# A change to a kernel

A Trainium2 kernel in Tile. Each change is traced through the code before it is run; then its result is given, and at the end why.

## The inputs

From the reference program:

~~~python
kernel_name = 'mk_conv_attn_hybrid_d2_conv_nchw256_f14e14'
~~~

The reference program's inputs, by name, type and shape:

~~~text
x: float32 [1, 256, 64, 64]
L0_conv_Wq: float32 [256, 256]
L0_conv_Wk: float32 [256, 256]
L0_conv_Wv: float32 [256, 256]
L0_conv_Wout: float32 [256, 768]
L0_conv_bout: float32 [256]
L1_attn_w_qkv: float32 [256, 768]
L1_attn_b_qkv: float32 [768]
L1_attn_w_out: float32 [256, 256]
L1_attn_b_out: float32 [256]
L1_ffn_Wr: float32 [256, 8]
L1_ffn_br: float32 [8]
L1_ffn_ln_g: float32 [8, 256]
L1_ffn_ln_b: float32 [8, 256]
L1_ffn_W1: float32 [8, 256, 1024]
L1_ffn_b1: float32 [8, 1024]
L1_ffn_W2: float32 [8, 1024, 256]
L1_ffn_b2: float32 [8, 256]
~~~

## The kernel

This version passes the check below. Parts that the changes do not touch are left out, as marked.

~~~python
from contextlib import ExitStack, nullcontext
import numpy as np
import concourse.bass as bass
import concourse.tile as tile
from concourse import mybir
from concourse._compat import with_exitstack
F32 = mybir.dt.float32
BF16 = mybir.dt.bfloat16
I32 = mybir.dt.int32
AF = mybir.ActivationFunctionType
ALU = mybir.AluOpType
AX = mybir.AxisListType
# ... lines 13 to 16 left out
N = 4096
NT = N // P
CH = 512
NCH = N // CH
IMG = 64
SW = 8
BH = 16
NB = IMG // BH
CELL = SW * SW
D = 32
GRP = 8
REACH = (4, 2, 1)
NW = len(REACH)
NE = 8
HID = 1024
SLOT = 256
# ... lines 33 to 42 left out
_MCELLS = [2 * r + 2 for r in REACH]
_MCELL0 = [sum(_MCELLS[:i]) for i in range(NW)]
_PARTS = {
    "": {"ident": P, "head": 4},
    "c": {"group": P, "xmask": 3 * SW, "ymask": SW * sum(_MCELLS), "ycut": 2 * SW},
    "k": {"sums": NCH // 4 * NW * D, "before8": CH, "sides": NB * (SW + IMG + 1)},
    "m": {"rank": NE, "iota": P, "before": P, "ones": P, "number": 1, "high": 2 * NT, "base": EARLY, "spare_early": 2 * EARLY, "spare": NU, "steps": N // SLOT, "unit": 3 * (NU - USUAL), "zero": 2 * NE},
# ... lines 50 to 55 left out
def constants():
# ... lines 57 to 61 left out
    a, b, c = p[:, None] % SW, p[:, None] // SW, np.arange(SW)[None, :]
    out[:, _AT["xmask"]] = np.concatenate([a >= 0 * c, a >= c, a < c], 1)
    rel = [np.arange(-SW * r, SW * r + BH)[None, :] for r in REACH]
    ys = [(b >= y - SW * r) & (b < y + SW * r) for r, y in zip(REACH, rel)]
    out[:, _AT["ymask"]] = np.concatenate(ys, 1)
    out[:, _AT["ycut"]] = np.concatenate([b % SW < c, b % SW >= c], 1)
# ... lines 68 to 70 left out
    y, c = np.divmod(np.arange(CH)[None, :], SW)
    out[:, _AT["before8"]] = (b < y) & (a < c)
    c, y = np.arange(SW)[None, :], np.arange(IMG + 1)[None, :]
    out[:, _AT["sides"]] = np.concatenate(
        [np.concatenate([(a < c) & (b >= 0), BH * m + b < y], 1) for m in range(NB)], 1
# ... lines 76 to 85 left out
    steps = SLOT * np.arange(N // SLOT)
    out[:, _AT["steps"]] = steps + np.minimum(steps, THIRD)
# ... lines 88 to 91 left out
def tile_conv_attn_hybrid(ctx: ExitStack, tc: tile.TileContext, a: dict, out: bass.AP):
# ... lines 93 to 134 left out
    less = keep.tile([P, NB], F32, name="less")
# ... lines 136 to 144 left out
    def first_root():
        nc.vector.tensor_scalar(norm1.rstd[:, :NB], norm1.var[:, :NB], 1.0 / C, 1e-5, op0=ALU.mult, op1=ALU.add)
        nc.vector.tensor_scalar_mul(norm1.var[:, :NB], norm1.var[:, :NB], 1.0 / C)
        nc.scalar.sqrt(norm1.rstd[:, :NB], norm1.rstd[:, :NB])
    def first_scales():
        norm1.end(0, NB)
        nc.vector.tensor_mul(less, less, norm1.rstd[:, :NB])
# ... lines 152 to 155 left out
    ahead = [lambda: None] + [lambda i=i: first_mean(i) for i in range(NB)]
    ahead += [lambda i=i: first_square(i) for i in range(NB)]
    ahead += [first_root, first_scales]
    ahead += [lambda i=i: first_applied(i) for i in range(NB)]
# ... lines 160 to 179 left out
    def behind(*stages):
        chains.append(list(stages))
# ... lines 182 to 195 left out
    with ExitStack() as phase:
        wts = phase.enter_context(tc.tile_pool(name="c_wts", bufs=1))
        ncell = sum(_MCELLS)
        mask = wts.tile([P, 2, ncell, CELL], F32, name="mask")
        mask0 = wts.tile([P, _MCELLS[-1], CELL], F32, name="mask0")
        ycut = wts.tile([P, 2, CELL], F32, name="ycut")
# ... lines 202 to 215 left out
        with (
            tc.tile_pool(name="c_x", bufs=1) as small,
            psum("c_ps0", 2) as ps,
        ):
# ... lines 220 to 222 left out
            def masks(to, ys, n, kind):
                xm = cst["xmask"][:, SW * kind : SW * (kind + 1)]
                nc.gpsimd.tensor_mul(
                    to.rearrange("p n (y c) -> p (n y) c", c=SW),
                    ys.unsqueeze(2).to_broadcast([P, SW * n, SW]),
                    xm.unsqueeze(1).to_broadcast([P, SW * n, SW]),
                )
            for kind in range(2):
                masks(mask[:, kind], cst["ymask"], ncell, kind + 1)
            masks(mask0, cst["ymask"][:, SW * _MCELL0[-1] :], _MCELLS[-1], 0)
# ... lines 233 to 265 left out
            for i in range(0, NCH, 2):
                for k in range(KC):
                    nc.vector.tensor_scalar(
                        act[:, k].rearrange("p (i y c) -> p y i c", y=IMG, c=SW)[:, :, i : i + 2, :],
                        x[:, k].rearrange("p (y i c) -> p y i c", y=IMG, c=SW)[:, :, i : i + 2, :],
# ... lines 271 to 275 left out
        rows = big.tile([P, NB, C // D, 4 * IMG], F32, tag="qk", name="rows")
        for b in range(NB):
            for q in range(4):
                nc.sync.dma_start(
                    rows[D * q : D * (q + 1), b],
                    a["x"].rearrange("(j c) (b q f) -> b q c j f", c=D, b=NB, q=4)[b, q],
# ... lines 282 to 286 left out
        def residual(b):
            for i in range(NCH):
                last = nc.vector.transpose(
                    t[:, NB * i + b, :C].rearrange("p (j c) -> p j c", c=D),
                    rows[:, b].rearrange("p j (y i c) -> p j y i c", y=4, c=SW)[:, :, :, i, :],
# ... lines 292 to 294 left out
        def prepare(g, w3, prep, ps):
# ... lines 296 to 302 left out
            st = prep.tile([P, NCH, SW, D], F32, tag="st", name="st", bufs=2)
            cells = []
            def sum_cells(part):
                if part % 2 == 0:
                    cells.append(two_banks())
                sp = cells[-1]
                for i in range(NT // 4 * part, NT // 4 * (part + 1)):
                    for u in range(2):
                        us = slice(CELL * u, CELL * (u + 1))
# ... lines 312 to 321 left out
                if part % 2:
                    some = slice(NCH // 2 * (part // 2), NCH // 2 * (part // 2 + 1))
                    for u in range(2):
                        with tc.issue_after(rooted.ins):
                            nc.scalar.copy(
                                st[:, some].rearrange("p i (m u) f -> p i m u f", u=2)[:, :, :, u, :],
                                sp[:, u, :].rearrange("p (i m f) -> p i m f", m=NB, f=D),
                            )
            ss = prep.tile([P, 4 * NT], F32, name="ss")
            for i4 in range(0, NT, 4):
# ... lines 332 to 349 left out
                nc.vector.tensor_reduce(ss[:, 4 * i4 : 4 * (i4 + 4)], heads(sq[:, at, :]), AX.X, ALU.add)
# ... lines 351 to 374 left out
            def near():
# ... lines 376 to 378 left out
                for i in range(1, SW):
                    nc.vector.tensor_add(st[:, :, i], st[:, :, i], st[:, :, i - 1])
                    yield
                def boxes(to, src, r, axis):
                    along = (lambda z, s: z[:, s]) if axis == 0 else (lambda z, s: z[:, :, s])
                    cut = lambda n: [P, n, SW, D] if axis == 0 else [P, SW, n, D]
                    last = lambda n: along(src, slice(SW - 1, SW)).to_broadcast(cut(n))
                    nc.scalar.copy(along(to, slice(0, r)), along(src, slice(r - 1, 2 * r - 1)))
                    n = SW + 1 - 2 * r
                    if n > 0:
                        nc.vector.tensor_sub(
                            along(to, slice(r, r + n)),
                            along(src, slice(2 * r - 1, SW)),
# ... lines 392 to 394 left out
                    nc.vector.tensor_sub(
                        along(to, slice(r + n, SW)), last(SW - r - n), along(src, slice(n, SW - r))
                    )
                for r in REACH[:2]:
                    half = prep.tile([P, NCH, SW, D], F32, tag="st", name="half", bufs=2)
# ... lines 400 to 403 left out
            ssum = {r: big.tile([P, NCH, SW, D], F32, tag=f"ssum{r}", name=f"ssum{r}") for r in REACH[:2]}
            steps = near()
            area = prep.tile([P, NCH, IMG + 1, SW], F32, tag="area", name="area")
# ... lines 407 to 409 left out
            for ix in range(NCH):
                pr = two_banks()
                for m in range(NB):
                    lhsT = kt[:, NB * ix + m, :]
                    nc.tensor.matmul(
                        pr[:, 0, P * m :], lhsT, ck["before8"][:, : CH - P * m], start=m == 0, stop=m == NB - 1
                    )
                    n = SW + IMG + 1
                    nc.tensor.matmul(
                        pr[:, 1, :n], lhsT, ck["sides"][:, n * m : n * (m + 1)], start=m == 0, stop=m == NB - 1
                    )
                left = side.unsqueeze(2).to_broadcast([P, IMG + 1, SW])
                with nullcontext() if ix else tc.issue_after(unit_v.ins):
                    nc.vector.tensor_add(
                        area[:, ix, :IMG, :], pr[:, 0, :].rearrange("p (y c) -> p y c", c=SW), left[:, :IMG]
                    )
                nc.vector.tensor_add(area[:, ix, IMG, :], pr[:, 1, :SW], left[:, IMG])
                upto = new_side()
                add = nc.vector.tensor_add(upto, pr[:, 1, SW:n], side)
                side, latest = upto, add
                if ix in (1, 2):
                    sum_cells(ix + 1)
                if not g and 1 <= ix <= NB:
                    with tc.issue_after(latest.ins):
                        residual(ix - 1)
                for _ in range(3 if ix > 1 else 0):
                    next(steps, None)
            for _ in steps:
# ... lines 438 to 445 left out
            for w, r in enumerate(REACH):
                h = SW * r
                tall = big.tile([P, NCH, IMG, SW], F32, tag="raw", name="tall")
# ... lines 449 to 464 left out
                y_c = lambda z: z.rearrange("p (y c) -> p y c", c=SW)
                whole = edge.unsqueeze(2).to_broadcast([P, IMG, SW])
                for lo in range(0, NCH, 4):
                    prod = prep.tile([P, 4, CH], F32, tag="st", name="prod", bufs=2)
                    at = lo
                    while at < lo + 4:
                        first, last = at < r, at + r >= NCH
                        n = 1 if at + 1 in (r, NCH - r, lo + 4) else 2
                        to, of = prod[:, at - lo : at - lo + n], lambda by: sums[:, at + by : at + by + n]
# ... lines 474 to 483 left out
                    for i in range(lo, lo + 4):
                        n = NCH // 4 * w + i // 4
                        nc.tensor.matmul(
                            den[D * (i % 4) : D * (i % 4 + 1), :],
                            ck["sums"][:, D * n : D * (n + 1)],
                            prod[:, i - lo, :],
                            start=w == 0 and lo == 0,
                            stop=w == NW - 1 and lo > 0,
                            skip_group_check=True,
                        )
                    if later:
                        later.pop(0)()
            for f in later:
                f()
            rec = big.tile([P, CH], F32, tag="rec", name="rec")
            nc.vector.tensor_scalar_add(rec, den, 1e-6)
            return qk, v, ssum, rec, woT
        chores = []
        def finish():
            while chores:
                chores.pop(0)()
        def step_done():
            tick()
            if chores:
                chores.pop(0)()
        turns, latest, latest_copy, owed = [0], [None], [None], [0]
        def masked(work, scs, used, pieces):
            turns[0] += 1
            both = turns[0] % 2
            if both and owed[0]:
                both, owed[0] = 0, owed[0] - 1
            sms = []
            for h, sc in enumerate(scs):
                sm = work.tile([P, CH], F32, tag="sm", name="sm", bufs=12)
                src, engine = sc, nc.vector
                if h == 1 or h == 3 and both:
                    copied = nc.scalar.copy(sm[:, :used], sc[:, :used])
                    latest_copy[0] = copied.ins
                    src, engine = sm, nc.gpsimd
                    if beside and not both:
                        with tc.issue_after(copied.ins), tc.issue_after(latest[0]):
                            beside.pop(0)()
                for at, n, mk in pieces:
                    to, of = (z[:, at : at + n].rearrange("p (m n) -> p m n", n=mk.shape[-1]) for z in (sm, src))
                    done = engine.tensor_mul(to, of, mk.unsqueeze(1).to_broadcast(list(to.shape)))
                    if engine is nc.vector:
                        latest[0] = done.ins
                sms.append(sm)
            return sms
        def joined(pieces):
            out = []
            for at, n, mk, key in pieces:
                if out and out[-1][3] == key:
                    out[-1][1] += n
                else:
                    out.append([at, n, mk, key])
            return [piece[:3] for piece in out]
        def packed(jobs):
            steps = []
            for job in jobs:
                if not steps or sum(j[0] for j in steps[-1]) + job[0] > CH:
                    steps.append([])
                steps[-1].append(job)
            return steps
        def attend(g, work, ps, qk, v, ssum, rec, woT):
            bank = lambda: ps.tile([P, CH], F32, tag="acc", name="ps_acc", bufs=2)
            score = lambda: ps.tile([P, CH], F32, tag="sc", name="ps_sc", bufs=6)
            qT, kT = qk[:, 0], qk[:, 1]
            hs = [slice(D * h, D * (h + 1)) for h in range(4)]
            qcells = qT.rearrange("p (i n) -> p i n", n=CH)
            raw = big.tile([P, NCH, CH], F32, tag="raw", name="raw")
            blocks = work.tile([P, NCH, 2, 4, D], F32, name="blocks")
            passes = [(r, b) for r in (2,) for b in (1, 2, 0, 3)]
            def next_blocks():
                if not passes:
                    return []
                r, b = passes.pop(0)
                def block(h):
                    with tc.issue_after(latest_copy[0]) if latest_copy[0] else nullcontext():
                        nc.scalar.activation(
                            blocks[:, :, :, h, :],
                            ssum[r][:, :, 2 * b : 2 * b + 2, :],
                            AF.Copy,
                            scale=cst["head"][:, h : h + 1],
                        )
                return [lambda h=h: block(h) for h in range(4)]
            for f in next_blocks():
                f()
            recs = dram.tile([P, CH], F32, name="recs")
            windows = (1, 0, 2)
            order = [(w, ix) for w in windows for ix in range(NCH)]
            held = []
            def fetch():
                if order:
                    w, ix = order.pop(0)
                    by = work.tile([P, CH], F32, name="by", bufs=2)
                    row = D * (ix % 4) + 4 * (NCH // 4 * w + ix // 4)
                    nc.sync.dma_start(by, recs[row : row + 4, :].unsqueeze(1).to_broadcast([4, D, CH]))
                    held.append(by)
            def turn_over():
                nc.sync.dma_start(recs, rec)
                for _ in range(2):
                    fetch()
            def reciprocal(z):
                with tc.issue_after(latest[0]):
                    nc.vector.reciprocal(z, z)
            for i in range(4):
                chores.append(lambda i=i: reciprocal(rec[:, tok(i)]))
            chores.append(turn_over)
            for w in windows:
                r = REACH[w]
                def division(ix, raw=raw):
                    nc.gpsimd.tensor_mul(raw[:, ix, :], raw[:, ix, :], held.pop(0))
                    owed[0] += 1
                    fetch()
                def projection(ix, raw=raw, w=w):
                    for b in range(0, NB, 2):
                        po = score().rearrange("p (i o) -> p i o", o=C)
                        for i in range(2):
                            nc.tensor.matmul(
                                po[:, i, :], raw[:, ix, tok(b + i)], woT[:, w, :], start=True, stop=True
                            )
                        to = t[:, NB * ix + b : NB * ix + b + 2, :C]
                        projected = nc.vector.tensor_add(to, po, to)
                    if g == KC - 1 and w == windows[-1]:
                        residual_done[0] = projected.ins
                        if ix == 0:
                            beside.extend(ahead)
                for b in (1, 2, 0, 3) if r > 1 else ():
                    accs = [bank() for _ in range(2)]
                    jobs = []
                    for kind, m in ((0, b + r // 2), (1, b - r // 2)):
                        for jx in range(NCH) if 0 <= m < NB else ():
                            lo, hi = max(0, jx - r + 1), min(NCH, jx + r)
                            jobs.append((CELL * (hi - lo), NB * jx + m, lo, hi, kind))
                    begun = [False]
                    steps = packed(jobs)
                    for step in steps:
                        scs = [score() for _ in range(4)]
                        at, places = 0, []
                        for n, i, lo, hi, kind in step:
                            for h in range(4):
                                for u in range(2):
                                    q0 = P * b + CELL * u
                                    nc.tensor.matmul(
                                        scs[h][CELL * u : CELL * (u + 1), at : at + n],
                                        kT[hs[h], P * i + CELL * u : P * i + CELL * (u + 1)],
                                        qcells[hs[h], lo:hi, q0 : q0 + CELL],
                                        start=True,
                                        stop=True,
                                        skip_group_check=True,
                                    )
                            places.append((at, n, i, lo, hi, ycut[:, kind], kind))
                            at += n
                        sms = masked(work, scs, at, joined((p[0], p[1], *p[-2:]) for p in places))
                        step_done()
                        def use(places=places, sms=sms, accs=accs, begun=begun, b=b, last=step is steps[-1], raw=raw, r=r):
                            if not begun[0]:
                                begun[0] = True
                                if r == 2:
                                    for u, ix in ((u, ix) for u in range(2) for ix in range(NCH)):
                                        q0 = P * b + CELL * u
                                        nc.tensor.matmul(
                                            accs[u][:, CELL * ix : CELL * (ix + 1)],
                                            blocks[:, ix, u].rearrange("p h d -> p (h d)"),
                                            qcells[:, ix, q0 : q0 + CELL],
                                            start=ix == 0,
                                            stop=False,
                                            skip_group_check=True,
                                        )
                                    chores[:0] = next_blocks()
                                else:
                                    for u, ix in ((u, ix) for u in range(2) for ix in range(NCH)):
                                        for h in range(4):
                                            q0 = P * b + CELL * u
                                            nc.tensor.matmul(
                                                accs[u][hs[h], CELL * ix : CELL * (ix + 1)],
                                                ssum[r][hs[h], ix, 2 * b + u, :],
                                                qcells[hs[h], ix, q0 : q0 + CELL],
                                                start=ix == 0,
                                                stop=False,
                                                skip_group_check=True,
                                            )
                            for at, n, i, lo, hi, *_ in places:
                                for h in range(4):
                                    for u in range(2):
                                        us = slice(CELL * u, CELL * (u + 1))
                                        nc.tensor.matmul(
                                            accs[u][hs[h], CELL * lo : CELL * hi],
                                            v[us, i, hs[h]],
                                            sms[h][us, at : at + n],
                                            start=False,
                                            stop=last and at == places[-1][0],
                                            skip_group_check=True,
                                        )
                            if last:
                                finish()
                                for u in range(2):
                                    q0 = P * b + CELL * u
                                    (nc.vector.tensor_copy if u else nc.scalar.copy)(
                                        raw[:, :, q0 : q0 + CELL], accs[u].rearrange("p (i n) -> p i n", n=CELL)
                                    )
                        behind(lambda: None, use)
                for ix in range(NCH):
                    acc = bank()
                    jobs = []
                    for jx, kind in ((ix - r, 1), (ix, 0), (ix + r, 2)):
                        if 0 <= jx < NCH and (kind or r == 1):
                            for m in (0, 3, 1, 2):
                                c0, c1 = max(0, 2 * m - r), min(SW, 2 * m + 2 + r)
                                key = kind, c0 - 2 * m + r, c1 - 2 * m + r
                                mk = mask[:, kind - 1, _MCELL0[w] :] if kind else mask0
                                mk = mk[:, key[1] : key[2]].rearrange("p n c -> p (n c)")
                                jobs.append((CELL * (c1 - c0), NB * jx + m, c0, c1, mk, key))
                    begun = [False]
                    steps = packed(jobs)
                    for step in steps:
                        scs = [score() for _ in range(4)]
                        at, places = 0, []
                        for n, i, c0, c1, *mk in step:
                            rows = CELL if len(step) == 1 else P
                            for h in range(4):
                                for u in range(0, P, rows):
                                    nc.tensor.matmul(
                                        scs[h][u : u + rows, at : at + n],
                                        kT[hs[h], P * i + u : P * i + u + rows],
                                        qT[hs[h], CH * ix + CELL * c0 : CH * ix + CELL * c1],
                                        start=True,
                                        stop=True,
                                        skip_group_check=True,
                                    )
                            places.append((at, n, i, c0, c1, *mk))
                            at += n
                        sms = masked(work, scs, at, joined((p[0], p[1], *p[-2:]) for p in places))
                        step_done()
                        def use(places=places, sms=sms, acc=acc, begun=begun, ix=ix, last=step is steps[-1], raw=raw, r=r, division=division, projection=projection):
                            for at, n, i, c0, c1, *_ in places:
                                for h in range(4):
                                    nc.tensor.matmul(
                                        acc[hs[h], CELL * c0 : CELL * c1],
                                        v[:, i, hs[h]],
                                        sms[h][:, at : at + n],
                                        start=not begun[0],
                                        stop=last and at == places[-1][0],
                                        skip_group_check=True,
                                    )
                                begun[0] = True
                            if last and r > 1:
                                nc.vector.tensor_add(raw[:, ix, :], acc, raw[:, ix, :])
                                chores.extend([lambda: division(ix), lambda: None, lambda: projection(ix)])
                            elif last:
                                if ix == 0:
                                    finish()
                                nc.vector.tensor_mul(raw[:, ix, :], acc, held.pop(0))
                                fetch()
                                chores.extend([lambda: None, lambda: projection(ix)])
                        behind(lambda: None, use)
            flush()
            finish()
        for g in range(KC):
            with tc.tile_pool(name="c_prep", bufs=1) as prep, psum("c_ps1", 2) as ps:
                of = prepare(g, w3, prep, ps)
            if g + 1 < KC:
                w3 = weights(g + 1)
            if g == KC - 1:
                with tc.issue_after(sigmoid[0]):
                    nc.scalar.sqrt(root, ident[:, :1])
                early_weights(early)
                nc.sync.dma_start(rows6[:4], a["L1_attn_b_qkv"][: 2 * C].rearrange("(m p) -> m p", p=P))
                nc.sync.dma_start(rows6[4:], a["L1_attn_b_out"].rearrange("(m p) -> m p", p=P))
            with tc.tile_pool(name="c_work", bufs=1) as work, psum("c_ps2", 1) as ps:
                attend(g, work, ps, *of)
    def to_channels(src, dst, ps):
# ... lines 757 to 766 left out
    def cutter(spaces):
        used = [0] * len(spaces)
        def cut(*shape, dt=F32):
            n = int(np.prod(shape))
            n = n if dt != BF16 else (n + 1) // 2
            k = next(k for k, z in enumerate(spaces) if used[k] + n <= z.shape[1])
# ... lines 773 to 777 left out
            if len(shape) > 1:
                z = z.rearrange(f"p ({' '.join(names)}) -> p {' '.join(names)}", **dict(zip(names, shape)))
            return z
        return cut
    def rsqrt_ops(x, y, part):
        bits = y.bitcast(I32)
        ops = [
            lambda: nc.vector.tensor_single_scalar(bits, x.bitcast(I32), 1, op=ALU.arith_shift_right),
            lambda: nc.vector.tensor_scalar(
                bits, bits, -1.0, float(0x5F3759DF), op0=ALU.mult, op1=ALU.add
            ),
        ]
        for _ in range(3):
            ops += [
                lambda: nc.vector.scalar_tensor_tensor(part, y, -0.5, y, op0=ALU.mult, op1=ALU.mult),
                lambda: nc.vector.tensor_mul(part, part, x),
                lambda: nc.vector.scalar_tensor_tensor(y, part, 1.5, y, op0=ALU.add, op1=ALU.mult),
# ... lines 795 to 816 left out
    def without(logit, hot):
        nc.vector.scalar_tensor_tensor(logit, hot, -1e30, logit, op0=ALU.mult, op1=ALU.add)
    def position_ops(hot, row, at, pos, whole, part, within, which, off):
        return [
            lambda: nc.vector.tensor_mul(at, hot, row.rearrange("p e i -> p i e")),
            lambda: nc.vector.tensor_reduce(pos, at, AX.X, ALU.add),
# ... lines 823 to 828 left out
    def row_ops(source, target, low, high, got, second, spare, spares):
        return [
            lambda: nc.vector.scalar_tensor_tensor(got, high, float(P), low, op0=ALU.mult, op1=ALU.add),
            lambda: nc.vector.tensor_scalar(second, got, N + 1.0, -float(N), op0=ALU.is_ge, op1=ALU.mult),
            lambda: nc.vector.tensor_add(second, second, got),
            lambda: nc.vector.tensor_scalar(source, second, -1.0, 0.0, op0=ALU.add, op1=ALU.max),
# ... lines 835 to 841 left out
    def two_norms(x, y, part, less):
        nc.vector.tensor_scalar_add(x[:, 0], norm2.var, 1e-5)
        nc.vector.scalar_tensor_tensor(x[:, 1], x[:, 0], 1e-5, norm2.var, op0=ALU.mult, op1=ALU.add)
        all_of(rsqrt_ops(x, y, part))
        nc.vector.scalar_tensor_tensor(less, norm2.mean, -1.0, y[:, 1], op0=ALU.mult, op1=ALU.mult)
    def early_routing(spaces):
# ... lines 848 to 878 left out
        def piece_of(cost, *ops):
            pieces.append((cost, ops))
        def norms():
            mean, var = (z[:, :M] for z in (norm2.mean, norm2.var))
            piece_of(0.25, lambda: nc.vector.tensor_scalar_add(x[:, 0], var, 1e-5))
            piece_of(
                0.25,
                lambda: nc.vector.scalar_tensor_tensor(
                    x[:, 1], x[:, 0], 1e-5, var, op0=ALU.mult, op1=ALU.add
# ... lines 888 to 911 left out
        def count(z):
            of = [z[:, E * M * n : E * M * (n + 1)] for n in range(2)]
            for to, by in zip(of, ("before", "ones")):
                nc.tensor.matmul(to, c[by], flat(chosen), start=True, stop=True)
            return lambda: nc.vector.tensor_copy(counted.rearrange("p n m -> p (n m)"), z[:, : 2 * E * M])
        def ranks():
            before, sums = counted[:, 0], counted[:, 1]
            piece_of(
                0.3,
                lambda: nc.vector.tensor_tensor_scan(
                    flat(upto), flat(on), sums, 0.0, op0=ALU.mult, op1=ALU.add
# ... lines 923 to 960 left out
        def scaled(i):
            to = staged[i // 2 % 2]
            for j in range(2):
                at = slice(i + j, i + j + 1)
                nc.vector.tensor_scalar(
                    to[:, j], t[:, i + j, :C], y[:, 1, at], less[:, at], op0=ALU.mult, op1=ALU.add
# ... lines 967 to 970 left out
        pieces.append((None, count))
# ... lines 972 to 974 left out
        pieces.append((None, invert))
# ... lines 976 to 991 left out
    with ExitStack() as phase:
# ... lines 993 to 1003 left out
        with (
            tc.tile_pool(name="a_in", bufs=1) as win,
            tc.tile_pool(name="a_ln", bufs=2) as work,
            psum("a_ps0", 8) as ps,
        ):
# ... lines 1009 to 1052 left out
            def turn(c):
                for i in range(NB * c, NB * (c + 1)):
# ... lines 1055 to 1077 left out
            def values(i):
                pv = ps.tile([P, CH], F32, tag="mm", name="ps_mm")
                for k in range(KC):
                    product = nc.tensor.matmul(
                        pv[:, : C + NE],
                        act[:, k, tok(i)],
                        weights_for(i // NB)[:, k, 2 * C :],
# ... lines 1085 to 1108 left out
            def scales(c):
                for i in range(NB * c, NB * (c + 1)):
                    norm.stats(i)
                norm.begin(NB * c, NB * (c + 1))
                norm.end(NB * c, NB * (c + 1))
# ... lines 1114 to 1116 left out
            for c in range(NCH):
# ... lines 1118 to 1126 left out
                for i in range(NB * c, NB * (c + 1)):
# ... lines 1128 to 1166 left out
        def next_of(name):
            rotating[name].append(rotating[name].pop(0))
            return rotating[name][-1]
        def weights(slot):
            early, *units = slot
            if early is None:
# ... lines 1173 to 1188 left out
            both.insert(
                2 if early is None else 0,
# ... lines 1191 to 1197 left out
        def run(slots, slot_ps, beside, done, bank):
            def load(slot):
# ... lines 1200 to 1202 left out
                rows, among = (lists[:, 0], P * ETILES) if slot[0] is not None else (source, N)
                xs = []
                with tc.issue_after(done["moved"]) if "moved" in done else nullcontext():
                    for q, n in widths(slot):
                        xs.append(next_of("xs" if n == P else "xs_third")[:n])
# ... lines 1208 to 1214 left out
            def enter(of, by_scalar, bank):
                *_, cols, xs = of
                xe = next_of("xe")
                for first in range(0, len(xs), 2):
                    some = xs[first : first + 2]
                    n = sum(x.shape[0] for x in some)
# ... lines 1221 to 1223 left out
                        for k in range(KC):
                            nc.tensor.transpose(tp[:, k, P * j : P * j + m], x[:, tok(k)], ident[:m, :m])
                    for k in range(KC):
                        gain, shift = (slice(NH + KC * n + k, NH + KC * n + k + 1) for n in range(2))
                        to = xe[:, k, P * first : P * first + n]
                        if by_scalar:
                            nc.scalar.activation(
                                to, tp[:, k, :n], AF.Identity, scale=cols[:, gain], bias=cols[:, shift]
                            )
                            continue
                        nc.vector.tensor_scalar(
                            to, tp[:, k, :n], cols[:, gain], cols[:, shift], op0=ALU.mult, op1=ALU.add
                        )
                return xe
            ahead = [load(slots[0])]
            yield
            ahead.append(load(slots[1]))
            yield
            xe = enter(ahead[0], slots[0][0] is not None, bank)
            yield
            (ps,) = slot_ps
            for slot, after in zip(slots, [*slots[1:], None]):
                x_now, n = xe, sum(n for _, n in widths(slot))
                w1, w2, b2, cols, _ = ahead.pop(0)
                if after and not ahead:
                    ahead.append(load(after))
                hid = next_of("hid")
                for m in range(NH):
                    hp = ps.tile([P, SLOT + THIRD], F32, tag="hp", name="ps_hp")
                    for k in range(KC):
                        nc.tensor.matmul(
                            hp[:, :n], w1[:, k, tok(m)], x_now[:, k, :n], start=k == 0, stop=k == KC - 1
                        )
                    done["gelu"] = nc.scalar.activation(
                        hid[:, m, :n], hp[:, :n], AF.Gelu, bias=cols[:, m : m + 1]
                    ).ins
                    if beside and (slot[0] or m >= NH // 2):
                        with tc.issue_after(done["gelu"]):
                            beside.pop(0)()
                    yield
                if after:
                    tp_bank = lambda: ps.tile([P, KC * SLOT], F32, tag="tp", name="ps_tp")
                    xe = enter(ahead[0], after[0] is not None, tp_bank)
                to = lists[:, 1] if slot[0] is not None else target
                for j, (q, n) in enumerate(widths(slot)):
                    yp = ps.tile([P, C], F32, tag="yp", name="ps_yp")
                    for m in range(NH):
                        product = nc.tensor.matmul(
                            yp[:n], hid[:, m, P * j : P * j + n], w2[:, m, :], start=m == 0, stop=m == NH - 1
                        )
                    y = next_of("y")[:n]
                    done["product"], done["y"] = product.ins, nc.vector.tensor_add(y, yp[:n], b2[:n]).ins
                    nc.gpsimd.indirect_dma_start(
                        out=yrows[:, :],
                        out_offset=bass.IndirectOffsetOnAxis(ap=to[:n, q : q + 1], axis=0),
                        in_=y,
                        in_offset=None,
                    )
                    yield
        usual = [(e, 2 * e, 2 * e + 1) for e in range(EARLY)]
        for first in range(THIRDS):
            usual.append((None, THIRDS + 2 * first, THIRDS + 2 * first + 1, first))
            for s in range(THIRDS + first, NS, THIRDS):
                usual.append((None, THIRDS + 2 * s, THIRDS + 2 * s + 1))
        assert len(usual) == EARLY + NS
        def route_and_run(work_on, slot_ps, beside, done):
            with ExitStack() as experts:
                pool = lambda name, bufs: experts.enter_context(tc.tile_pool(name=name, bufs=bufs))
                wts, small = pool("m_wts", 1), pool("m_small", 1)
                slot_ps.append(experts.enter_context(psum("m_ps", 2)))
                cst.update(constants_of("m", wts))
                br = row_on_all("L1_ffn_br", NE, wts)
                def each(name):
                    return small.tile([P, NT, NE], F32, name=name)
                def one(name):
                    return small.tile([P, NT], F32, name=name)
                def advance(n):
                    for _ in range(n):
                        next(work_on)
                with ExitStack() as routing:
                    pool = lambda name, bufs: routing.enter_context(tc.tile_pool(name=name, bufs=bufs))
                    r_ps = routing.enter_context(psum("r_ps", 1))
                    bank, _ = banks(r_ps)
                    r_work = pool("r_work", 2)
                    x, y, part = (small.tile([P, 2, NT], F32, name=f"{n}_norms") for n in ("x", "y", "part"))
                    less = one("less")
                    two_norms(x, y, part, less)
                    rstd, again = y[:, 0], y[:, 1]
                    advance(1)
                    z = act.rearrange("p k n -> p (k n)").rearrange("p (i c) -> p i c", c=C)
                    def scaled(i):
                        nc.scalar.activation(
                            z[:, i, :], t[:, i, :C], AF.Identity, scale=again[:, i : i + 1], bias=less[:, i : i + 1]
                        )
                        if i % 4 == 3:
                            nc.sync.dma_start(
                                zrows[P * (i - 3) : P * (i + 1), :].rearrange("(i p) c -> p i c", p=P),
                                z[:, i - 3 : i + 1, :],
                            )
                    beside.extend(lambda i=i: scaled(i) for i in range(ETILES, NT))
                    logit = each("logit")
                    all_of(logit_ops(logit, 0, NT, rstd, br))
                    hots, most = [], [one(f"most{n}") for n in range(2)]
                    for n in range(2):
                        hots.append(each(f"hot{n}"))
                        all_of(best_ops(hots[n], most[n], each(f"first{n}"), one(f"place{n}"), logit, cst["rank"]))
                        if n == 0:
                            without(logit, hots[0])
                    chosen = small.tile([P, NE, NT], F32, name="chosen")
                    nc.vector.tensor_add(chosen.rearrange("p e i -> p i e"), hots[0], hots[1])
                    advance(9)
                    flat = lambda v: v.rearrange("p e i -> p (e i)")
                    both = bank()
                    counts, sums = (both[:, NE * NT * n : NE * NT * (n + 1)] for n in range(2))
                    with tc.issue_after(done["product"]):
                        nc.tensor.matmul(counts[:, : NE * NT], cst["before"], flat(chosen), start=True, stop=True)
# ... lines 1340 to 1347 left out
                    nc.vector.tensor_tensor_scan(flat(upto), flat(on), flat(per_tile), 0.0, op0=ALU.mult, op1=ALU.add)
# ... lines 1349 to 1355 left out
                    nc.vector.tensor_tensor(
                        more,
                        total.unsqueeze(2).to_broadcast([P, NE, N // SLOT]),
                        cst["steps"].unsqueeze(1).to_broadcast([P, NE, N // SLOT]),
# ... lines 1360 to 1363 left out
                    nc.vector.tensor_reduce(wholes, more, AX.X, ALU.add)
                    nc.vector.tensor_scalar_mul(inside, wholes, float(SLOT))
                    size, ends, begins = (small.tile([P, 2, NE], F32, name=x) for x in ("size", "ends", "begins"))
# ... lines 1367 to 1369 left out
                    nc.vector.tensor_tensor_scan(
                        ends.rearrange("p n e -> p (n e)"),
# ... lines 1372 to 1375 left out
                        op1=ALU.add,
                    )
                    nc.vector.tensor_sub(begins, ends, size)
                    nc.vector.tensor_sub(begins[:, 1], begins[:, 1], thirds)
                    first_slot, others = begins[:, 0], begins[:, 1]
                    with_thirds, slots_used = ends[:, 0, NE - 1 :], ends[:, 1, NE - 1 :]
# ... lines 1382 to 1394 left out
                    nc.vector.tensor_scalar(
                        base, others, float(SLOT), float(P * THIRDS), op0=ALU.mult, op1=ALU.add
# ... lines 1397 to 1405 left out
                    def owners():
# ... lines 1407 to 1419 left out
                        nc.vector.tensor_tensor(
                            past,
                            slot_of.unsqueeze(2).to_broadcast([P, NS + n, 2 * NE]),
                            ends.rearrange("p n e -> p (n e)").unsqueeze(1).to_broadcast([P, NS + n, 2 * NE]),
# ... lines 1424 to 1426 left out
                        nc.vector.tensor_reduce(owner, past, AX.X, ALU.add)
# ... lines 1428 to 1441 left out
                    for by, at, to, op in zip(
# ... lines 1443 to 1502 left out
        def project(prs, tiles, result, then=None):
            for pr, i in zip(prs, tiles):
# ... lines 1505 to 1508 left out
            for pr, i in zip(prs, tiles):
# ... lines 1510 to 1515 left out
        with tc.If(tame > 0) as branch:
            with (
                tc.tile_pool(name="a_work", bufs=1) as work,
                tc.tile_pool(name="a_dram", bufs=1, space=bass.MemoryType.DRAM) as dram,
                psum("a_ps1", 1) as ps,
            ):
# ... lines 1522 to 1535 left out
                packed = lambda z: z.rearrange("h (j c) -> (h j) c", c=CH // D)
# ... lines 1537 to 1546 left out
                def scores(r, i):
                    qc, g = rounds[r]
                    step = NT * r + i
# ... lines 1550 to 1554 left out
                    for hd in (1, 2, 3, 0):
                        hs = slice(D * hd, D * (hd + 1))
                        to = three[:, hd - 1] if hd else one
                        for u in range(2):
                            nc.tensor.matmul(
                                to[CELL * u : CELL * (u + 1), :],
                                qk[hs, 1, g, P * i + CELL * u : P * i + CELL * (u + 1)],
# ... lines 1562 to 1577 left out
                    elif moved(r, i):
                        moving = nc.gpsimd.dma_start(buffers[sums_of[r, other]], pe, accum_op=ALU.add)
                        done["moved"] = moving.ins
                        free.append((step + 6, n))
                    else:
                        free.append((step + 3, n))
                def moved(r, i):
                    return i in by_dma and (r < last or i < NT - 8)
                def add(r, i):
# ... lines 1587 to 1601 left out
                def gather(r):
# ... lines 1603 to 1605 left out
                    free.append((NT * (r + 1) + 8, sums_of[r, other]))
                held, latest, turned = [], [], []
                def pack(r):
# ... lines 1609 to 1611 left out
                    with tc.issue_after(emptied[0]):
                        emptied.append(nc.scalar.copy(rec, den).ins)
                    some = work.tile([P, CH // D], F32, name="some")
                    nc.sync.dma_start(dens, rec[::D, :])
                    nc.sync.dma_start(some, packed(dens))
                    held.append(some)
                    free.append((NT * (r + 1) + 11, sums_of[r, own]))
                def turn():
# ... lines 1620 to 1622 left out
                    nc.sync.dma_start(packed(recs), some)
# ... lines 1624 to 1627 left out
                    held.append(rec)
# ... lines 1629 to 1642 left out
                for cost, ops in pieces:
                    if cost is None:
# ... lines 1645 to 1656 left out
                def some_projections(n, also=None):
# ... lines 1658 to 1661 left out
                    return project(
                        [pr[:, j] for j in range(n)], tiles, lambda k, i: result(k, i // NB)[:, tok(i % NB)], then
                    )
                for s, (r, i) in enumerate(places):
# ... lines 1666 to 1681 left out
                    if s < len(places) - 2:
                        add(r, i)
# ... lines 1684 to 1686 left out
                    if r == last and i in (0, NT - 3):
                        with tc.issue_after(turned[0]):
                            next(work_on)
# ... lines 1690 to 1697 left out
                next(work_on)
# ... lines 1699 to 1706 left out
        with branch.Else():
            with (
                tc.tile_pool(name="b_big", bufs=1) as bigb,
                tc.tile_pool(name="b_work", bufs=2) as work,
                psum("b_ps", 2) as ps,
            ):
# ... lines 1713 to 1758 left out
                for cost, ops in pieces:
                    if cost is None:
# ... lines 1761 to 1764 left out
                for _ in range(3):
                    next(work_on)
# ... lines 1767 to 1775 left out
        with ExitStack() as ending:
# ... lines 1777 to 1780 left out
            by_band = yrows[: 2 * N, :].rearrange("(n i b p) c -> n b p i c", n=2, b=NB, p=P)
            for b in range(NB):
                for i4 in range(0, NCH, 4):
                    ys = []
                    for n in range(2):
                        ys.append(work.tile([P, 4, C], F32, tag=f"y{n}", name=f"y{n}"))
                        (nc.scalar if n else nc.sync).dma_start(ys[n], by_band[n, b, :, i4 : i4 + 4, :])
                    for i in range(4):
                        at = NB * (i4 + i) + b
                        for n in range(2):
                            nc.vector.scalar_tensor_tensor(
                                t[:, at, :C], ys[n][:, i, :], top[n][:, at : at + 1], t[:, at, :C],
                                op0=ALU.mult, op1=ALU.add,
# ... lines 1794 to 1797 left out
                        nc.scalar.copy(
                            img[:, :, BH * b : BH * (b + 1), SW * (i4 + i) : SW * (i4 + i + 1)],
                            op[:, :C].rearrange("p (k y c) -> p k y c", k=KC, c=SW),
# ... lines 1801 to 1806 left out
def kernel(**inputs):
# ... lines 1808 to 1817 left out
    aps = {
        k[3:]: nc.dram_tensor(k, v.shape, mybir.dt.from_np(v.dtype), kind="ExternalInput").ap()
        for k, v in arrays.items()
    }
    out = nc.dram_tensor("out", (C, N), F32, kind="ExternalOutput").ap()
# ... lines 1823 to 1826 left out
~~~

## The check

Each version is built for the chip and then run in the instruction-level simulator with its race detector on. The run must end, and the outputs must be finite and agree with the reference within bounds. A version can fail by a data race, a semaphore race, a deadlock, NaN or inf, wrong values, a read of memory that it has not written, or a refusal by the build. The simulator fills memory that was never written with NaN and refuses most reads of bytes that still belong to an earlier tile. Tile gives a tile its slot at its first write; tiles of one tag take their slots in the order in which the code first writes them, while other ready work may be reordered; a deadlock over slots is found when the kernel is built.

## Change 1, to the kernel above

~~~diff
--- before.py
+++ after.py
@@ -1278,6 +1278,7 @@
                         out_offset=bass.IndirectOffsetOnAxis(ap=to[:n, q : q + 1], axis=0),
                         in_=y,
                         in_offset=None,
+                        compute_op=ALU.add,
                     )
                     yield
         usual = [(e, 2 * e, 2 * e + 1) for e in range(EARLY)]
~~~

### Trace

1. The diff has one hunk, inside `run`. The scatter `nc.gpsimd.indirect_dma_start(out=yrows[:, :], out_offset=..., in_=y, in_offset=None, ...)` gains `compute_op=ALU.add`. It touches the DRAM rows `yrows`, the rotating SBUF tile `y`, and the index column `to[:n, q : q + 1]`. No PSUM bank, tag or shape changes, and no instruction is added or removed.

2. Meaning of the operand. Before, each listed row of `yrows` was overwritten with a row of `y`. Now each listed row is read, added to a row of `y`, and written back. The new access is a read of `yrows` at the scattered rows.

3. Is an accumulate legal on this queue? The Trainium skill's DMA page ties accumulate during DMA to SWDGE, meaning DMAs issued from GpSimd, and speaks of indirect scatter with accumulate-add. The call is on `nc.gpsimd`. The kernel already has `nc.gpsimd.dma_start(buffers[sums_of[r, other]], pe, accum_op=ALU.add)`. That call spells its keyword `accum_op`, while the indirect call uses `compute_op`; the two are different builders and the printed lines do not show the signature of the second. `y` comes from `nc.vector.tensor_add(y, yp[:n], b2[:n])`. The dtype of `yrows` is left out, but the final stage reads it by plain `nc.scalar`/`nc.sync` DMA into `work.tile([P, 4, C], F32, ...)`. Since HWDGE cannot cast, `yrows` must be F32. No rule met here refuses the instruction.

4. First trip, slot 0 `(0, 0, 1)`: `slot[0]` is 0, so `to = lists[:, 1]`. For j = 0, `yp[:n]` gets its NH matmuls with `start=m == 0`, then the vector add gives `y`. The scatter sends n rows to the rows in `to[:n, q : q + 1]`. What do those rows hold at that moment? No earlier slot exists, so only an initialiser could have filled them.

5. Search for an initialiser. The printed uses of `yrows` are the scatter and `by_band = yrows[: 2 * N, :].rearrange(...)`, read at the end. The other printed DRAM writes name `zrows`, `recs` and `dens`. The constant `"zero": 2 * NE` is 16 columns wide, far from the 2·4096 rows of C that a clear of `yrows` would need. The allocation of `yrows` is left out, so a clear there cannot be excluded by quotation. The overwriting scatter had no need for one on routed rows.

6. Middle and last trips. Does an earlier slot fill a later slot's rows? The final stage weights `ys[0]` by `top[0]` and `ys[1]` by `top[1]`, taking row at·P + p of each half. Each (choice, token) pair therefore has its own row, computed by the one expert it was routed to. `row_ops` forms `second` and `source` from `got`, with `is_ge` against N + 1, which agrees with two disjoint halves. Each real row is thus touched once over all slots, and its addend is whatever the memory held originally. Later trips meet the same state as slot 0.

7. Spare entries. Unfilled slot positions go to the rows made by `spare` and `spares`, presumably beyond 2N since `by_band` cuts at `2 * N`. The skill warns that a repeated index in one accumulating scatter keeps only one addend, and that an accumulate beside another access of the same bytes loses writes. Whether the spares repeat is in left-out lines. Those rows are outside the result, so values lost there would not reach `t`. A race on them stays possible but is not shown.

8. Ordering between scatters and the final reads. The destination AP is still all of `yrows`, and a read-modify-write touches the same AP the write did. Tile's tracking therefore orders the final reads after the scatters as before. The rotation of `y` through `next_of("y")` is unchanged.

9. Consequence for values. Never-written DRAM is filled with NaN, and NaN plus a finite `y` is NaN. The accumulate stores NaN in the routed rows. The tail then runs `nc.vector.scalar_tensor_tensor(t[:, at, :C], ys[n][:, i, :], top[n][...], t[:, at, :C], op0=ALU.mult, op1=ALU.add, ...)`, so NaN would enter `t`, then `img` and `out`, unless a check on the tail's reads stops it first. It cannot stay finite and wrong unless the memory had held finite data.

10. Weighing. First comes the accumulate onto unwritten `yrows`, met on every schedule at the first scatter unless an unseen clear exists. It should show as NaN on the way or in `out`; a report as a read of unwritten memory is the near alternative. A race on spare rows and a refused keyword rank below. The forecast is NaN arising from the first accumulating scatter.

Verdict before the run: it produces NaN or inf (chance of passing: 5 in 100).

### Result

The version produced NaN or inf.

~~~text
NonfiniteError: yrows_14023 has 131072 nan elements, 100%
~~~

## Trying a fix

Steps 5 and 9 found it. The message's 131072 nan elements in yrows match one final `work.tile([P, 4, C], F32, ...)` load, 128·4·256, with C likely 256. Zeros must reach the first 2N rows once, before any scatter; `run` might be entered again, so `route_and_run` supplies them.

~~~diff
--- before.py
+++ after.py
@@ -1332,4 +1332,9 @@
                             without(logit, hots[0])
                     chosen = small.tile([P, NE, NT], F32, name="chosen")
+                    nc.vector.memset(chosen, 0.0)
+                    nc.sync.dma_start(
+                        yrows[: 2 * N, :].rearrange("(p r) c -> p r c", p=P),
+                        chosen.rearrange("p e i -> p (e i)").unsqueeze(1).to_broadcast([P, 2 * N // P, C]),
+                    )
                     nc.vector.tensor_add(chosen.rearrange("p e i -> p i e"), hots[0], hots[1])
                     advance(9)
~~~

The first scatter is traced in `advance(9)`, after the clear, and both name `yrows`, so it waits for the zeros; 0 + y is y. `chosen` holds NE·NT = 256 elements, one row if C is 256, so no space is added, and its `tensor_add` waits for the clear's read. Risks are the broadcast source, spare rows still NaN but unread by the tail, and a race between accumulates. The first run reached the tail, which favours a pass. Chance of passing: 77 in 100.

The patched version passed the check.

The pass confirms that zeroing the first 2N rows ahead of the scatters is enough in the simulator; the patched version was not run on a chip. The patch cures the fault and keeps the accumulate. It adds waits, among them these: the `tensor_add` into `chosen` waits for the clear's read of that tile, and the scatters wait for the clear's write. That `run` might be entered again is a guess at left-out lines. That the first scatter falls in `advance(9)` rests on the steps of `work_on` taken before `route_and_run`; the printed ones are three in each branch, and the order of the calls is left out. The spare rows stay uncleared, and the run says nothing of their contents.

## Why change 1 failed

An accumulating DMA is a read, an add and a write back, so every destination row that is read later needs a written value before its first addend. The rule comes from the meaning of the operator together with the check's NaN fill. Before the change the scatter overwrote each routed row, so its earlier contents never mattered and no clear was needed.

A chip would be harmed as well. The Trainium skill's DMA page says an accumulate reads its destination and writes it later, so whatever that DRAM held would be added to the expert output.

The trace in hindsight. The forecast was right. Step 5 decided it, by finding no initialiser among the printed uses of `yrows`, and step 9 drew the NaN from it. The 16 columns of `"zero": 2 * NE` recount correctly from `NE = 8`. The failing run settles the doubt of step 5 about an unseen clear, and that of step 3: the build accepted `compute_op`. Steps 5 and 7 rested on left-out lines, and step 6 inferred disjoint rows from part of `row_ops` and from `by_band`; the patched version, which accumulates onto zeros and passes, agrees with step 6. It also raised no race, though whether the spare indices of step 7 repeat stays unsettled. The NaN's path into `out` in step 9 is not shown, as the message stops at `yrows`.

To carry over. When a scatter or other DMA write gains an accumulate operator, find the line that initialises every destination row that is read later, before the first such DMA; a destination that was only ever overwritten usually has none.
